# A change to a kernel

A Trainium2 kernel in raw Bass. Each change is traced through the code before it is run; then its result is given, and at the end why.

## The inputs

The reference program's inputs, by name, type and shape:

~~~text
x: float32 [1, 128, 256]
ctx_1024: float32 [1, 12544, 256]
mask_BxSxS2_bf0: bool [1, 128, 12544]
L0_xattn_Wq: float32 [256, 256]
L0_xattn_bq: float32 [256]
L0_xattn_Wk: float32 [256, 256]
L0_xattn_bk: float32 [256]
L0_xattn_Wv: float32 [256, 256]
L0_xattn_bv: float32 [256]
L0_attn_Wqvk: float32 [256, 768]
L0_attn_Wo: float32 [256, 256]
L0_ffn_w_gate: float32 [768, 256]
L0_ffn_w_up: float32 [768, 256]
L0_ffn_w_down: float32 [256, 768]
~~~

## The kernel

This version passes the check below. Parts that the changes do not touch are left out, as marked.

~~~python
import concourse.bass as bass
from concourse import mybir
from contextlib import ExitStack
H = 16
HD = 16
D = H * HD
Q = 128
SK = 12544
F = 768
P = 128
DC = D // P
KT = SK // P
T = 7
NB = KT // T
BK = T * P
HK = BK // 2
HT = H // DC
PR = H // 2
SLOTS = 3
SR = SLOTS * 2 * HD
VW = HD + 1
# ... lines 22 to 30 stand in the diff
FT = F // P
FH = F // 2
def perceiver_layer(nc: bass.Bass, x_d, ctx_d, maskn_d, maskt_d, wqn_d, wqr_d, bqn_d, bqr_d, wk_d, bk_d, wv_d, bv_d,
# ... lines 34 to 36 left out
    ALU, ACT, AX = mybir.AluOpType, mybir.ActivationFunctionType, mybir.AxisListType
# ... lines 38 to 40 left out
    with ExitStack() as stack_of_contexts:
        enter = stack_of_contexts.enter_context
        def sb(name, shape, dt=f32):
            return enter(nc.sbuf_tensor(name, shape, dt))
        def sem(name):
            return enter(nc.semaphore(name))
        early = sb("early", [P, 2 * DC * BK + 2 * BK + 2 * T * H * VW])
# ... lines 48 to 51 left out
        kf = early[:, o1:o1 + 2 * BK].rearrange("p (m k) -> p m k", m=2)
        o2 = o1 + 2 * BK
        v_new = early[:, o2:o2 + 2 * T * H * VW].rearrange("p (b t h w) -> p b t h w", b=2, t=T, h=H)
        WN = 3 * DC * F
        w_raw = early[:, 0:WN]
        late = early[:, WN:WN + 4096]
        k_hi = sb("k_hi", [P, 2, DC, BK], f32r)
        k_lo = sb("k_lo", [P, DC, BK], f32r)
        k_stack = sb("k_stack", [P, 2, PR, BK], f32r)
        ctx_parts = k_stack[:, 1, :, :].rearrange("p (b c l) k -> p b c l k", b=2, c=2)
# ... lines 62 to 68 stand in the diff
        q_pad = sb("q_pad", [P, H, Q], f32r)
        q_stack = sb("q_stack", [P, PR, 2, Q], f32r)
        wqr = sb("wqr", [P, DC * PR * SR])
# ... lines 72 to 75 left out
        wqvk = sb("wqvk", [P, DC, 3 * D])
        wo = sb("wo", [P, DC, D])
# ... lines 78 to 81 left out
        eye = sb("eye", [P, P])
        head_mask = sb("head_mask", [P, HT])
        pair_mask = sb("pair_mask", [P, 2])
# ... lines 85 to 89 left out
        zeros_b = sb("zeros_b", [P, 512], bf16)
        ones_c = sb("ones_c", [P, 1])
# ... lines 92 to 95 left out
        x1 = sb("x1", [P, D])
        x2 = sb("x2", [P, D])
        x3 = sb("x3", [P, D])
        xn = sb("xn", [P, D])
        xt = sb("xt", [P, DC, Q])
        block_max = sb("block_max", [P, 2, H])
        row_max = sb("row_max", [P, H])
        peak = sb("peak", [P, 2])
        stats = sb("stats", [P, 24])
        small = sb("small", [P, 16])
        flag_f = sb("flag_f", [P, 1])
# ... lines 107 to 116 stand in the diff
        ctx_in = sem("ctx_in")
        mask_in = [sem(f"mask_in{i}") for i in range(2)]
# ... lines 119 to 121 left out
        v_stored = [sem(f"v_stored{i}") for i in range(2)]
# ... lines 123 to 127 left out
        max_copied, run_taken = sem("max_copied"), sem("run_taken")
        k_projected, k_evacuated, v_projected, v_evacuated = (
            sem(n) for n in ("k_projected", "k_evacuated", "v_projected", "v_evacuated"))
# ... lines 131 to 133 left out
        scored, exp_done, prob_slots_free, sums_done = (
            sem(n) for n in ("scored", "exp_done", "prob_slots_free", "sums_done"))
        sqrt_asked, sqrt_done = sem("sqrt_asked"), sem("sqrt_done")
        q_ready, q_projected, q_copied, q_spread = sem("q_ready"), sem("q_projected"), sem("q_copied"), sem("q_spread")
        normed, transposed, transposed_copied = sem("normed"), sem("transposed"), sem("transposed_copied")
        flag_asked, flag_summed, flag_ready = sem("flag_asked"), sem("flag_summed"), sem("flag_ready")
        sums_copied, sums_turned = sem("sums_copied"), sem("sums_turned")
        weights_ready, weights_turned, weights_copied = sem("weights_ready"), sem("weights_turned"), sem("weights_copied")
        qk_projected, v2_projected, qk_copied, v2_copied = (
            sem(n) for n in ("qk_projected", "v2_projected", "qk_copied", "v2_copied"))
        self_scored, self_shifted, self_exp, probs_turned, probs_copied, self_attended = (
            sem(n) for n in ("self_scored", "self_shifted", "self_exp", "probs_turned", "probs_copied", "self_attended"))
        wv_ready, wv_turned, wv_copied, wo_done = sem("wv_ready"), sem("wv_turned"), sem("wv_copied"), sem("wo_done")
        peak_ready, peak_spread = sem("peak_ready"), sem("peak_spread")
        ffn_projected, gate_ready, sig_ready = sem("ffn_projected"), sem("gate_ready"), sem("sig_ready")
        o_ready, o_turned, o_copied, down_done, result_ready = (
            sem(n) for n in ("o_ready", "o_turned", "o_copied", "down_done", "result_ready"))
        dve_steps, act_steps = sem("dve_steps"), sem("act_steps")
        s_probs = middle[:, 0:H * Q].rearrange("p (h k) -> p h k", h=H)
        s_probs_t = middle[:, H * Q:2 * H * Q].rearrange("p (h q) -> p h q", h=H)
# ... lines 154 to 158 left out
        down_wt = wqr[:, 0:FT * D].rearrange("p (t o) -> p t o", t=FT)
        q2_pad = late[:, 0:H * Q].rearrange("p (h q) -> p h q", h=H)
        k2_t = late[:, H * Q:H * Q + DC * Q].rearrange("p (m k) -> p m k", m=DC)
        v2_sb = late[:, 2304:2304 + H * VW].rearrange("p (h w) -> p h w", h=H)
        sums_sb = late[:, 2688:3200]
# ... lines 164 to 166 left out
        qr = v_in[0:SR, 0:PR * Q].rearrange("p (a q) -> p a q", a=PR)
        qh = v_in[0:SR, PR * Q:2 * PR * Q].rearrange("p (a q) -> p a q", a=PR)
        hidden = late[:, 3 * F:4 * F]
        hidden_t = middle[:, 0:F].rearrange("p (t q) -> p t q", t=FT)
        block = enter(nc.Block())
        @block.sync
        def _(sp):
# ... lines 174 to 181 left out
            sp.dma_start(head_mask[:], headmask_d).then_inc(masks_in, 16)
            sp.dma_start(pair_mask[0:SR, :], pairmask_d).then_inc(masks_in, 16)
            sp.dma_start(causal[:], causal_d).then_inc(masks_in, 16)
            sp.dma_start(bk[:], bk_d).then_inc(bk_in, 16)
            sp.dma_start(wqr[:, :], wqr_d).then_inc(wqr_in, 16)
            sp.dma_start(mask_all.rearrange("p (b k) -> p b k", b=NB), maskn_d.rearrange("b p k -> p b k")).then_inc(mask_all_in, 16)
# ... lines 188 to 192 left out
            sp.dma_start(wqvk[:], wqvk_d).then_inc(attn_w_in, 16)
            sp.dma_start(wo[:], wo_d).then_inc(attn_w_in, 16)
# ... lines 195 to 198 left out
            def store(s, par):
                for m in range(DC):
                    sp.wait_ge(hi_ready, s * DC + m + 1)
# ... lines 202 to 208 stand in the diff
                store(i * 2 - 2, 0)
                load(i * 2 + 1, 1)
                store(i * 2 - 1, 1)
            def load_back(b, par):
                for m in range(DC):
                    for slot in range(SLOTS):
                        src = (k_lo_d if slot == 2 else k_hi_d)[b, m]
# ... lines 216 to 227 stand in the diff
                sp.wait_ge(v_stored[b], 16)
                load_back(b, b)
            store(NB - 1, 1)
            for m in range(DC):
                for par in range(2):
                    sp.wait_ge(hi_stored[par][m], 16 * NB // 2)
                sp.wait_ge(lo_stored[m], 16 * NB)
            for par in range(2):
                sp.wait_ge(v_stored[par], 16 * NB // 2)
            sp.wait_ge(lo_ready, NB * DC)
            sp.wait_ge(row_max_ready, NB + 1)
            sp.dma_start(up_raw, wup_d).then_inc(ffn_w_in, 16)
            sp.dma_start(gate_raw, wgate_d).then_inc(ffn_w_in, 16)
            sp.dma_start(down_raw, wdown_d).then_inc(ffn_w_in, 16)
# ... lines 242 to 248 stand in the diff
        def _(pool):
            fills = (early[:, o2:],
# ... lines 251 to 255 left out
            nc.gpsimd.memset(zeros_b[:], 0.0).then_inc(consts_set, 1)
            pool.wait_ge(consts_set, 4)
            def split_context(s, par):
                pool.wait_ge(ctx_hi_ready, s + 1)
                nc.gpsimd.tensor_tensor(ctx_lo[:, par].rearrange("p c k -> p (c k)"), ctx_t,
                                        ctx_hi[:, par].rearrange("p c k -> p (c k)").bitcast(f32),
                                        ALU.subtract).then_inc(ctx_split, 1)
            def split(s, par, first, last=False):
# ... lines 264 to 268 left out
                if not first:
                    pool.wait_ge(max_scored, (s - 1) * H)
# ... lines 271 to 277 stand in the diff
                                            ALU.mult).then_inc(hi_ready, 1)
                    pool.wait_ge(hi_ready, s * DC + m + 1)
                    if not (first and par == 0):
                        pool.wait_ge(lo_stored[m], s * 16)
                    nc.gpsimd.tensor_tensor(k_lo[:, m, :], kf[:, m, :], k_hi[:, par, m, :].bitcast(f32),
                                            ALU.subtract).then_inc(lo_ready, 1)
# ... lines 284 to 303 stand in the diff
                split(i * 2 + 1, 1, False)
# ... lines 305 to 311 stand in the diff
                pool.dma_start(mask_w[:, b, :], maskt_d[b]).then_inc(mask_t_in[b], 16)
            with pool.Fori(1, NB // 2) as i:
                for par in range(2):
                    pool.wait_ge(mask_cast, i * 2 + par + NB - 1)
                    pool.dma_start(mask_w[:, par, :], maskt_d[i * 2 + par]).then_inc(mask_t_in[par], 16)
        @block.scalar
        def _(act):
            steps = [0]
            def link(instruction):
                steps[0] += 1
                instruction.then_inc(act_steps, 1)
                act.wait_ge(act_steps, steps[0])
            def high_context(s, par):
                act.wait_ge(ctx_in, s * 16 + 16)
                nc.scalar.copy(ctx_hi[:, par].rearrange("p c k -> p (c k)"), ctx_t).then_inc(ctx_hi_ready, 1)
            act.wait_ge(sqrt_asked, 1)
            nc.scalar.activation(small[:, 1:2], small[:, 0:1], ACT.Sqrt).then_inc(sqrt_done, 1)
# ... lines 329 to 351 stand in the diff
                    act.wait_ge(max_scored, (s - 1) * H)
# ... lines 353 to 367 stand in the diff
            evacuate(1, 1, True)
            with act.Fori(1, NB // 2 - 1) as i:
# ... lines 370 to 373 left out
            for h in VIA_ACT:
                copy_scores(NB - 1, h)
            act.wait_ge(max_rows_ready, 1)
            nc.scalar.mul(q_stack[SR:SR + 1, 0:PR // 2, :, :].rearrange("p a b q -> p (a b q)"),
                          ps_a[SR:SR + 1, 0:2, :].rearrange("p a q -> p (a q)"), 1.0).then_inc(max_rows_set, 1)
            with act.Fori(0, NB // 2) as i:
                for u in range(2 * UNITS):
# ... lines 381 to 392 stand in the diff
            for n in range(3):
# ... lines 394 to 396 left out
            for g in range(4):
                act.wait_ge(self_shifted, g + 1)
                nc.scalar.activation(s_probs[:, 4 * g:4 * g + 4, :], s_probs[:, 4 * g:4 * g + 4, :], ACT.Exp,
                                     scale=1.0 / D ** 0.5).then_inc(self_exp, 1)
# ... lines 401 to 407 stand in the diff
            nc.scalar.activation(sig, gate_q, ACT.Sigmoid).then_inc(sig_ready, 1)
            act.wait_ge(result_ready, 1)
            act.dma_start(out_d, x3[:]).then_inc(out_stored, 16)
        @block.vector
        def _(dve):
            steps = [0]
            def link(instruction):
                steps[0] += 1
                instruction.then_inc(dve_steps, 1)
                dve.wait_ge(dve_steps, steps[0])
            def layernorm(src, nth):
                link(nc.vector.bn_stats(stats[:, 0:6], src))
                link(nc.vector.bn_aggr(stats[:, 8:10], stats[:, 0:6]))
                nc.vector.tensor_scalar(small[:, 0:1], stats[:, 9:10], 1e-5, None, ALU.add).then_inc(sqrt_asked, 1)
# ... lines 422 to 427 left out
            def copy_turned(nth, psum):
                dve.wait_ge(transposed, nth)
                nc.vector.tensor_copy(xt[:, :, :].rearrange("p c q -> p (c q)"), psum).then_inc(transposed_copied, 1)
# ... lines 431 to 442 left out
            dve.wait_ge(masks_in, 48)
            nc.vector.tensor_copy(causal_b[:], causal[:])
            dve.wait_ge(mask_all_in, 16)
            nc.vector.tensor_reduce(flag_f[:], mask_all, AX.X, ALU.max).then_inc(flag_asked, 1)
# ... lines 447 to 457 left out
            link(nc.vector.tensor_scalar(bqr[0:SR, :], bqr[0:SR, :], HD ** -0.5, None, ALU.mult))
# ... lines 459 to 483 stand in the diff
                nc.vector.tensor_tensor(row_max[:, 0:ND], row_max[:, 0:ND], block_max[:, par, 0:ND],
# ... lines 485 to 490 left out
            for tiles, at in ((run_early, ND), (run_late[:, :, :], ND + 2)):
                width = BK // 2
# ... lines 493 to 497 left out
            nc.vector.tensor_scalar(neg_max[:], row_max[:], -1.0, None, ALU.mult).then_inc(row_max_ready, 1)
            dve.wait_ge(max_rows_ready, 2)
            nc.vector.tensor_scalar(q_stack[SR:SR + 1, PR // 2:PR, :, :].rearrange("p a b q -> p (a b q)"),
                                    ps_a[SR:SR + 1, 2:4, :].rearrange("p a q -> p (a q)"), 1.0, None,
                                    ALU.mult).then_inc(max_rows_set, 1)
# ... lines 503 to 517 left out
            nc.vector.tensor_tensor(w_blocks, w_blocks, scale_b, ALU.mult).then_inc(weights_ready, 1)
            dve.wait_ge(bv_in, 16)
            link(nc.vector.tensor_tensor(x1[:], x0[:], bv[:], ALU.add))
            with dve.Fori(1, NB // 2) as i:
                for par in range(2):
                    cast_mask(par, i * 16 + 16, (i * 2 + par - 1) * UNITS)
# ... lines 524 to 539 stand in the diff
                    x3[:, m * Q:(m + 1) * Q].unsqueeze(1).to_broadcast([P, HT, Q]),
                    head_mask[:, :].unsqueeze(2).to_broadcast([P, HT, Q]), ALU.mult)
# ... lines 542 to 548 stand in the diff
                link(nc.vector.tensor_reduce(block_max[:, 0, 4 * g:4 * g + 4], scores, AX.X, ALU.max))
                nc.vector.tensor_tensor(s_probs[:, 4 * g:4 * g + 4, :], scores,
# ... lines 551 to 564 stand in the diff
                                                   AX.XY if len(view.shape) == 3 else AX.X, ALU.max, apply_absolute_value=True)
# ... lines 566 to 572 stand in the diff
            def quantise(dst, src, n):
                link(nc.vector.tensor_scalar(dst, src, small[:, 10 + n:11 + n], MAGIC, ALU.mult, ALU.add))
                link(nc.vector.tensor_scalar(dst, dst, MAGIC, 32767.0, ALU.subtract, ALU.min))
                return nc.vector.tensor_scalar(dst, dst, -32768.0, small[:, 8 + n:9 + n], ALU.max, ALU.mult)
# ... lines 577 to 583 stand in the diff
            quantise(gate_q.rearrange("p (n f) -> p n f", n=2), gate_ps, 1).then_inc(gate_ready, 1)
            link(quantise(up_q.rearrange("p (n f) -> p n f", n=2), up_ps, 0))
# ... lines 586 to 593 left out
            peaks([hidden], 4)
            quantise(hidden, hidden, 0).then_inc(o_ready, 1)
# ... lines 596 to 622 stand in the diff
                if work is None:
# ... lines 624 to 628 left out
            def score_for_max(s, par, h, masked):
                m = h // HT
                if h % HT == 0:
# ... lines 632 to 647 stand in the diff
                        last = nc.tensor.matmul(out, big_eye[:], mask_b[:, par, n * HK:(n + 1) * HK], start=False, stop=True)
# ... lines 649 to 670 left out
            for slot in range(H):
# ... lines 672 to 679 stand in the diff
                pe.wait_ge(q_ready, 1)
                pe.wait_ge(q_copied, 1)
# ... lines 682 to 692 left out
                pe.wait_ge(row_max_ready, NB + 1)
                columns = [h for h in range(H) if h not in VIA_ACT] + list(VIA_ACT)
                for h in range(H):
                    last = nc.tensor.matmul(ps_a[SR:SR + 1, h // 4, (h % 4) * Q:(h % 4 + 1) * Q], neg_max[:, columns.index(h):columns.index(h) + 1], eye_b[:],
# ... lines 697 to 726 stand in the diff
                    pe.wait_ge(stack_in[par], (b - par) * 48 + 96)
                    if masked:
                        pe.wait_ge(mask_cast, b + NB + 1)
                def two_blocks(i, final):
                    for u in range(2 * UNITS):
                        n = i * (2 * UNITS) + u
                        pe.wait_ge(exp_done, n + 1)
                        if not (final and u >= 2 * UNITS - 2):
                            nxt = (u + 2) % (2 * UNITS)
                            if nxt == 0:
# ... lines 737 to 759 stand in the diff
            tiles += [(down_raw, o, t) for t in range(FT) for o in range(DC)]
            for n, (raw, t, c) in enumerate(tiles):
# ... lines 762 to 785 stand in the diff
                for k in range(4):
# ... lines 787 to 789 left out
                nc.tensor.matmul(ps_a[:, g, :], big_eye[:], causal_b[:, :].unsqueeze(1).to_broadcast([P, 4, Q]),
                                 start=False, stop=True, skip_group_check=True).then_inc(self_scored, 1)
            pe.wait_ge(weights_copied, 9)
            pe.wait_ge(v2_copied, 1)
            def attend_self(g):
# ... lines 795 to 801 stand in the diff
                pe.wait_ge(self_exp, g + 1)
# ... lines 803 to 824 stand in the diff
            turn_rows(3)
# ... lines 826 to 832 left out
            spread_peaks(3, 1)
# ... lines 834 to 846 stand in the diff
    import numpy as np
# ... lines 848 to 889 left out
~~~

## The check

Each version is built for the chip and then run in the instruction-level simulator with its race detector on. The run must end, and the outputs must be finite and agree with the reference within bounds. A version can fail by a data race, a semaphore race, a deadlock, NaN or inf, wrong values, a read of memory that it has not written, or a refusal by the build. The simulator fills memory that was never written with NaN and refuses most reads of bytes that still belong to an earlier tile.

## Change 1, to the kernel above

~~~diff
--- before.py
+++ after.py
@@ -22,9 +22,15 @@
 VIA_ACT = (1, 4, 6, 9, 11, 14)
 NA = len(VIA_ACT)
 ND = H - NA
-UNITS = 2 * T
-PROJECTIONS = (("k", 0, 0), ("v", 0), ("k", 0, 1), ("v", 1), ("v", 2), None, ("k", 1, 0), ("v", 3), None,
-               ("k", 1, 1), ("v", 4), None, ("v", 5), None, ("v", 6), None)
+BUFFER = tuple(h % 3 for h in range(H - 1)) + (1,)
+UP = 6
+GROUPS = [range(g, min(g + UP, T * PR)) for g in range(0, T * PR, UP)]
+UNITS = len(GROUPS)
+SLOTS_P = 4
+V_TILES = [range(t, min(t + 2, T)) for t in range(0, T, 2)]
+NV = len(V_TILES)
+PROJECTIONS = (("k", 0, 0), None, ("v", 0), None, ("k", 0, 1), None, ("v", 1), None,
+               ("k", 1, 0), None, ("v", 2), None, ("k", 1, 1), None, ("v", 3), None)
 MAGIC = 12582912.0
 BIG = -float(2 ** 60)
 BLOCK = 32
@@ -62,7 +68,7 @@
         ctx_hi, ctx_lo = ctx_parts[:, :, 0], ctx_parts[:, :, 1]
         middle = sb("middle", [P, 4 * 8 * Q])
         mask_all = middle[:, 0:SK // 4].bitcast(i32)
-        probs = middle[:, :].rearrange("p (s n) -> p s n", s=4)
+        probs = [area[:, n * UP * 2 * Q:(n + 1) * UP * 2 * Q] for area in (middle, late) for n in range(2)]
         v_in = sb("v_in", [P, 2 * T * H * VW])
         v_ring = v_in[:, :].rearrange("p (b t h w) -> p b t h w", b=2, t=T, h=H)
         w_kv = v_in[:, 2 * PR * Q:2 * PR * Q + 2 * DC * D]
@@ -107,10 +113,12 @@
         flag_i = sb("flag_i", [1, 1], i32)
         w_scale = sb("w_scale", [P, WN // BLOCK])
         w_rec = sb("w_rec", [P, WN // BLOCK])
-        ps_a = enter(nc.psum_tensor("ps_a", [P, 4, 512], f32))
-        ps_k = enter(nc.psum_tensor("ps_k", [P, 2, 512], f32))
-        ps_v = enter(nc.psum_tensor("ps_v", [P, 2, 512], f32))
-        attended = ps_k[:, 0, :]
+        ps_a = enter(nc.psum_tensor("ps_a", [P, 6, 512], f32))
+        ps_k = enter(nc.psum_tensor("ps_k", [P, 512], f32))
+        ps_v = enter(nc.psum_tensor("ps_v", [P, 512], f32))
+        attended = ps_k[:, :]
+        ps_x = ps_a[:, 4, :]
+        turn_banks = (ps_v[:, :], ps_a[:, 5, :])
         x_in, eye_in, wqn_in, wqr_in, bq_in, masks_in = (sem(n) for n in ("x_in", "eye_in", "wqn_in", "wqr_in", "bq_in", "masks_in"))
         wkv_in, bk_in, bv_in, mask_all_in, attn_w_in, ffn_w_in = (
             sem(n) for n in ("wkv_in", "bk_in", "bv_in", "mask_all_in", "attn_w_in", "ffn_w_in"))
@@ -202,7 +210,7 @@
                     sp.dma_start(k_hi_d[s, m], k_hi[:, par, m, :].bitcast(f32)).then_inc(hi_stored[par][m], 16)
                     sp.wait_ge(lo_ready, s * DC + m + 1)
                     sp.dma_start(k_lo_d[s, m], k_lo[:, m, :].bitcast(f32)).then_inc(lo_stored[m], 16)
-                sp.wait_ge(v_evacuated, s * T + T)
+                sp.wait_ge(v_evacuated, s * NV + NV)
                 sp.dma_start(v_d[s], v_new[:, par].rearrange("p t h w -> p (t h w)")).then_inc(v_stored[par], 16)
             with sp.Fori(1, NB // 2) as i:
                 load(i * 2, 0)
@@ -216,12 +224,12 @@
                         sp.dma_start(k_stack[slot * 32:slot * 32 + 32, par, m * PR // 2:(m + 1) * PR // 2, :].bitcast(f32),
                                      src.rearrange("(p r) k -> r p k", r=2 * HD)).then_inc(stack_in[par], 16)
                 sp.dma_start(v_in[:, par * T * H * VW:(par + 1) * T * H * VW], v_d[b]).then_inc(v_back[par], 16)
-            sp.wait_ge(q_spread, 6)
+            sp.wait_ge(q_spread, 1)
             sp.wait_ge(w_split, 1)
             for b in range(2):
                 if b == 1:
                     store(NB - 2, 0)
-                    sp.wait_ge(v_projected, NB * T)
+                    sp.wait_ge(v_projected, NB * NV)
                 for m in range(DC):
                     sp.wait_ge(hi_stored[b][m], 16)
                     sp.wait_ge(lo_stored[m], 16 * (b + 1))
@@ -242,7 +250,7 @@
             with sp.Fori(1, NB // 2) as i:
                 for par in range(2):
                     b = i * 2 + par
-                    sp.wait_ge(prob_slots_free, (b - 1) * UNITS + 4)
+                    sp.wait_ge(prob_slots_free, (b - 1) * UNITS + SLOTS_P)
                     load_back(b, par)
             sp.wait_ge(out_stored, 16)
         @block.gpsimd
@@ -271,7 +279,7 @@
                 for m in range(DC):
                     if m or last:
                         pool.wait_ge(lo_ready, s * DC + m)
-                    pool.wait_ge(k_evacuated, s * DC + m + 1)
+                    pool.wait_ge(k_evacuated, (s * DC + m + 1) * 2)
                     if not first:
                         pool.wait_ge(hi_stored[par][m], (s - par) * 8)
                     nc.gpsimd.tensor_tensor(k_hi[:, par, m, :], kf[:, m, :], ones_c[:, 0:1].to_broadcast([P, BK]),
@@ -284,20 +292,6 @@
             split_context(0, 0)
             pool.wait_ge(ctx_split, 1)
             split(0, 0, True)
-            spreads = [0]
-            def spread(instruction):
-                spreads[0] += 1
-                instruction.then_inc(q_spread, 1)
-                pool.wait_ge(q_spread, spreads[0])
-            pool.wait_ge(q_copied, 1)
-            pool.wait_ge(masks_in, 48)
-            for ab in range(2):
-                spread(nc.gpsimd.tensor_scalar(q_stack[0:SR, :, ab, :], qr, pair_mask[0:SR, ab:ab + 1], None, ALU.mult))
-            lo = slice(32, 64)
-            for ab in range(2):
-                spread(nc.gpsimd.tensor_scalar(qh[lo], qr[lo], pair_mask[lo, ab:ab + 1], None, ALU.mult))
-                spread(nc.gpsimd.tensor_tensor(q_stack[lo, :, ab, :], qh[lo], q_stack[lo, :, ab, :].bitcast(f32),
-                                               ALU.subtract))
             split(1, 1, True)
             with pool.Fori(1, NB // 2 - 1) as i:
                 split(i * 2, 0, False)
@@ -305,7 +299,7 @@
             split(NB - 2, 0, False)
             split(NB - 1, 1, False, last=True)
             pool.wait_ge(lo_ready, NB * DC)
-            pool.wait_ge(v_projected, NB * T)
+            pool.wait_ge(v_projected, NB * NV)
             nc.gpsimd.memset(k_stack[SR:SR + 1, 1, :, :].bitcast(f32), 1.0).then_inc(consts_set, 1)
             pool.wait_ge(mask_cast, NB)
             for b in range(2):
@@ -329,23 +323,25 @@
             high_context(0, 0)
             act.wait_ge(bk_in, 16)
             act.wait_ge(consts_set, 1)
-            def evacuate_keys(s, m, first):
-                act.wait_ge(k_projected, s * DC + m + 1)
-                if not first:
+            def evacuate_keys(s, m, n, first):
+                act.wait_ge(k_projected, (s * DC + m) * 2 + n + 1)
+                if not first and n == 0:
                     act.wait_ge(lo_ready, (s - 1) * DC + m + 1)
-                nc.scalar.activation(kf[:, m, :].rearrange("p (n k) -> p n k", n=2), ps_k[:, :, 0:HK], ACT.Identity,
+                nc.scalar.activation(kf[:, m, n * HK:(n + 1) * HK], ps_k[:, 0:HK], ACT.Identity,
                                      bias=bk[:, m:m + 1]).then_inc(k_evacuated, 1)
-            def evacuate_values(s, par, t):
-                act.wait_ge(v_projected, s * T + t + 1)
-                nc.scalar.copy(v_new[:, par, t, :, 0:HD],
-                               ps_v[:, (par + t) % 2, 0:D].rearrange("p (h d) -> p h d", h=H)).then_inc(v_evacuated, 1)
+            def evacuate_values(s, par, k):
+                act.wait_ge(v_projected, s * NV + k + 1)
+                tiles = V_TILES[k]
+                nc.scalar.copy(v_new[:, par, tiles[0]:tiles[-1] + 1, :, 0:HD],
+                               ps_v[:, 0:len(tiles) * D].rearrange("p (t h d) -> p t h d", t=len(tiles), h=H)
+                               ).then_inc(v_evacuated, 1)
             def copy_scores(s, h):
                 k = VIA_ACT.index(h)
                 act.wait_ge(max_scored, s * H + h + 1)
                 if not (isinstance(s, int) and s == 0 and k < 2):
                     act.wait_ge(run_taken, s * NA + k - 1)
                 nc.scalar.copy(staged[:, k % 2, :].rearrange("p (n k) -> p n k", n=2),
-                               ps_a[:, 2 * (h % 2):2 * (h % 2) + 2, 0:HK]).then_inc(max_copied, 1)
+                               ps_a[:, 2 * BUFFER[h]:2 * BUFFER[h] + 2, 0:HK]).then_inc(max_copied, 1)
             def evacuate(s, par, first, last=False):
                 act.wait_ge(mask_in[par], (s - par) * 8 + 16)
                 if not first:
@@ -353,15 +349,15 @@
                 nc.scalar.copy(mask_b[:, par, :], mask_u[:, par, :]).then_inc(mask_cast, 1)
                 if not last:
                     if not (first and par == 0):
-                        act.wait_ge(v_projected, s * T)
+                        act.wait_ge(v_projected, s * NV)
                     high_context(s + 1, 1 - par)
                 if not first:
                     act.wait_ge(v_stored[par], (s - par) * 8)
                 for slot, work in enumerate(PROJECTIONS):
                     if work and work[0] == "v":
                         evacuate_values(s, par, work[1])
-                    if work and work[0] == "k" and work[2] == 1:
-                        evacuate_keys(s, work[1], first and par == 0)
+                    if work and work[0] == "k":
+                        evacuate_keys(s, work[1], work[2], first and par == 0)
                     if slot in VIA_ACT and not (first and par == 0):
                         copy_scores(s - 1, slot)
             evacuate(0, 0, True)
@@ -381,12 +377,13 @@
                     n = i * 2 * UNITS + u
                     act.wait_ge(scored, n + 1)
                     act.wait_ge(prob_slots_free, n + 1)
-                    half = u % 2
-                    nc.scalar.activation(probs[:, u % 4, :], ps_a[:, 2 * half:2 * half + 2, :].rearrange("p a n -> p (a n)"),
+                    width = len(GROUPS[u % UNITS]) * 2 * Q
+                    nc.scalar.activation(probs[u % SLOTS_P][:, 0:width],
+                                         ps_a[:, 3 * (u % 2):3 * (u % 2) + 3, :].rearrange("p a n -> p (a n)")[:, 0:width],
                                          ACT.Exp).then_inc(exp_done, 1)
             def copy_weights(n, dst):
                 act.wait_ge(weights_turned, n + 1)
-                nc.scalar.copy(dst, ps_v[:, n % 2, :]).then_inc(weights_copied, 1)
+                nc.scalar.copy(dst, turn_banks[n % 2]).then_inc(weights_copied, 1)
             flat_wt = v_in[:, 0:2 * DC * F]
             for n in range(6):
                 copy_weights(n, flat_wt[:, n * 512:(n + 1) * 512])
@@ -401,7 +398,7 @@
             for g in range(4):
                 act.wait_ge(probs_turned, g + 1)
                 nc.scalar.copy(s_probs_t[:, 4 * g:4 * g + 4, :].rearrange("p h q -> p (h q)"),
-                               ps_v[:, g % 2, :]).then_inc(probs_copied, 1)
+                               turn_banks[g % 2]).then_inc(probs_copied, 1)
             act.wait_ge(sqrt_asked, 3)
             nc.scalar.activation(small[:, 1:2], small[:, 0:1], ACT.Sqrt).then_inc(sqrt_done, 1)
             act.wait_ge(gate_ready, 1)
@@ -459,25 +456,34 @@
             nc.vector.scalar_tensor_tensor(qr, ps_a[0:SR, 2:4, :].rearrange("p a (b q) -> p (a b) q", q=Q), HD ** -0.5,
                                            bqr[0:SR, :].unsqueeze(2).to_broadcast([SR, PR, Q]), ALU.mult,
                                            ALU.add).then_inc(q_copied, 1)
+            dve.wait_ge(q_copied, 1)
+            for ab in range(2):
+                link(nc.vector.tensor_scalar(q_stack[0:SR, :, ab, :], qr, pair_mask[0:SR, ab:ab + 1], None, ALU.mult))
+            lo = slice(32, 64)
+            for ab in range(2):
+                link(nc.vector.tensor_scalar(qh[lo], qr[lo], pair_mask[lo, ab:ab + 1], None, ALU.mult))
+                last = nc.vector.tensor_tensor(q_stack[lo, :, ab, :], qh[lo], q_stack[lo, :, ab, :].bitcast(f32), ALU.subtract)
+                if ab == 0:
+                    link(last)
+            last.then_inc(q_spread, 1)
             nc.vector.memset(row_max[:], -3.0e38)
             for tile in (run_early, run_late[:, :, :]):
                 nc.vector.memset(tile, -3.0e38)
             dve.wait_ge(flag_summed, 1)
-            nc.vector.tensor_scalar(flag_i[0:1, 0:1], ps_v[0:1, 1, 0:1], 0.0, None, ALU.is_gt).then_inc(flag_ready, 1)
+            nc.vector.tensor_scalar(flag_i[0:1, 0:1], ps_v[0:1, 0:1], 0.0, None, ALU.is_gt).then_inc(flag_ready, 1)
             def running(h):
                 k = VIA_ACT.index(h)
                 return run_early[:, k, :] if k < 2 else run_late[:, k - 2, :]
             def maxima(s, par):
                 taken = 0
                 for h in range(H):
-                    half = h % 2
                     if h in VIA_ACT:
                         k = VIA_ACT.index(h)
                         dve.wait_ge(max_copied, s * NA + k + 1)
                         nc.vector.tensor_tensor(running(h), running(h), staged[:, k % 2, :], ALU.max).then_inc(run_taken, 1)
                         continue
                     dve.wait_ge(max_scored, s * H + h + 1)
-                    nc.vector.tensor_reduce(block_max[:, par, taken:taken + 1], ps_a[:, 2 * half:2 * half + 2, 0:HK],
+                    nc.vector.tensor_reduce(block_max[:, par, taken:taken + 1], ps_a[:, 2 * BUFFER[h]:2 * BUFFER[h] + 2, 0:HK],
                                             AX.XY, ALU.max).then_inc(max_taken, 1)
                     taken += 1
                 dve.wait_ge(max_taken, s * ND + ND)
@@ -524,16 +530,16 @@
             dve.wait_ge(sums_done, 1)
             nc.vector.tensor_copy(sums_sb, attended).then_inc(sums_copied, 1)
             dve.wait_ge(sums_turned, 1)
-            turned = ps_k[:, 1, :].rearrange("p (h r) -> p h r", r=32)
+            turned = ps_x.rearrange("p (h r) -> p h r", r=32)
             link(nc.vector.reciprocal(stats[:, 0:H], turned[:, :, HD]))
             link(nc.vector.tensor_tensor(xn[:, :].rearrange("p (h d) -> p h d", h=H), turned[:, :, 0:HD],
                                          stats[:, 0:H].unsqueeze(2).to_broadcast([P, H, HD]), ALU.mult))
             link(nc.vector.tensor_tensor(x1[:], x1[:], xn[:], ALU.add))
             layernorm(x1[:], 2).then_inc(normed, 1)
-            copy_turned(2, ps_k[:, 0, 0:D])
+            copy_turned(2, ps_k[:, 0:D])
             dve.wait_ge(qk_projected, 1)
-            nc.vector.tensor_copy(x3[:], ps_k[:, 1, 0:D])
-            link(nc.vector.tensor_copy(k2_t.rearrange("p m k -> p (m k)"), ps_k[:, 1, D:2 * D]))
+            nc.vector.tensor_copy(x3[:], ps_x[:, 0:D])
+            link(nc.vector.tensor_copy(k2_t.rearrange("p m k -> p (m k)"), ps_x[:, D:2 * D]))
             for m in range(DC):
                 last = nc.vector.tensor_tensor(
                     q2_pad[:, m * HT:(m + 1) * HT, :],
@@ -542,7 +548,7 @@
             last.then_inc(qk_copied, 1)
             dve.wait_ge(v2_projected, 1)
             nc.vector.memset(v2_sb[:, :, HD:VW], 1.0)
-            nc.vector.tensor_copy(v2_sb[:, :, 0:HD], ps_k[:, 0, D:2 * D].rearrange("p (h d) -> p h d", h=H)).then_inc(v2_copied, 1)
+            nc.vector.tensor_copy(v2_sb[:, :, 0:HD], ps_k[:, D:2 * D].rearrange("p (h d) -> p h d", h=H)).then_inc(v2_copied, 1)
             for g in range(4):
                 dve.wait_ge(self_scored, g + 1)
                 scores = ps_a[:, g, :].rearrange("p (h k) -> p h k", h=4)
@@ -551,14 +557,14 @@
                                         block_max[:, 0, 4 * g:4 * g + 4].unsqueeze(2).to_broadcast([P, 4, Q]),
                                         ALU.subtract).then_inc(self_shifted, 1)
             dve.wait_ge(self_attended, 1)
-            summed = ps_k[:, 1, 0:H * VW].rearrange("p (h w) -> p h w", h=H)
+            summed = ps_x[:, 0:H * VW].rearrange("p (h w) -> p h w", h=H)
             link(nc.vector.reciprocal(stats[:, 0:H], summed[:, :, HD]))
             nc.vector.tensor_tensor(xn[:, :].rearrange("p (h d) -> p h d", h=H), summed[:, :, 0:HD],
                                     stats[:, 0:H].unsqueeze(2).to_broadcast([P, H, HD]), ALU.mult).then_inc(wv_ready, 1)
             dve.wait_ge(wv_turned, 1)
-            nc.vector.tensor_copy(xt[:, :, :].rearrange("p c q -> p (c q)"), ps_k[:, 0, 0:D]).then_inc(wv_copied, 1)
+            nc.vector.tensor_copy(xt[:, :, :].rearrange("p c q -> p (c q)"), ps_k[:, 0:D]).then_inc(wv_copied, 1)
             dve.wait_ge(wo_done, 1)
-            link(nc.vector.tensor_tensor(x2[:], ps_k[:, 1, 0:D], x1[:], ALU.add))
+            link(nc.vector.tensor_tensor(x2[:], ps_x[:, 0:D], x1[:], ALU.add))
             def peaks(views, nth):
                 for n, view in enumerate(views):
                     last = nc.vector.tensor_reduce(peak[:, n:n + 1], view,
@@ -566,7 +572,7 @@
                 last.then_inc(peak_ready, 1)
                 dve.wait_ge(peak_spread, nth)
                 link(nc.vector.tensor_reduce(small[:, 8:8 + len(views)],
-                                             ps_k[:, 1, 0:len(views) * P].rearrange("p (n k) -> p n k", k=P), AX.X, ALU.max))
+                                             ps_x[:, 0:len(views) * P].rearrange("p (n k) -> p n k", k=P), AX.X, ALU.max))
                 link(nc.vector.tensor_scalar(small[:, 8:8 + len(views)], small[:, 8:8 + len(views)], 1.0 / 32767.0, 1e-12,
                                              ALU.mult, ALU.max))
                 link(nc.vector.reciprocal(small[:, 10:10 + len(views)], small[:, 8:8 + len(views)]))
@@ -577,7 +583,7 @@
             link(layernorm(x2[:], 3))
             peaks([xn[:]], 1)
             quantise(xn[:], xn[:], 0).then_inc(normed, 1)
-            copy_turned(3, ps_k[:, 0, 0:D])
+            copy_turned(3, ps_k[:, 0:D])
             dve.wait_ge(ffn_projected, 1)
             up_ps, gate_ps = ps_a[:, 0:2, 0:FH], ps_a[:, 2:4, 0:FH]
             peaks([up_ps, gate_ps], 2)
@@ -596,27 +602,27 @@
             for n in range(2):
                 dve.wait_ge(o_turned, n + 1)
                 nc.vector.tensor_copy(hidden_t[:, 3 * n:3 * n + 3, :].rearrange("p t q -> p (t q)"),
-                                      ps_v[:, n, 0:3 * Q]).then_inc(o_copied, 1)
+                                      turn_banks[n][:, 0:3 * Q]).then_inc(o_copied, 1)
             dve.wait_ge(down_done, 1)
-            nc.vector.tensor_tensor(x3[:], ps_k[:, 0, 0:D], x2[:], ALU.add).then_inc(result_ready, 1)
+            nc.vector.tensor_tensor(x3[:], ps_k[:, 0:D], x2[:], ALU.add).then_inc(result_ready, 1)
         @block.tensor
         def _(pe):
             part_pairs = ((w_hi, ctx_hi), (w_hi, ctx_lo), (w_lo, ctx_hi))
             terms = [(w, part, c) for w, part in part_pairs for c in range(DC)]
             def project_keys(s, par, m, n):
-                if n == 0 and not (isinstance(s, int) and s == 0 and m == 0):
-                    pe.wait_ge(k_evacuated, s * DC + m)
+                if not (isinstance(s, int) and s == 0 and m == 0 and n == 0):
+                    pe.wait_ge(k_evacuated, (s * DC + m) * 2 + n)
                 for k, (w, part, c) in enumerate(terms):
-                    last = nc.tensor.matmul(ps_k[:, n, 0:HK], w[:, 0, c, m * P:(m + 1) * P],
+                    last = nc.tensor.matmul(ps_k[:, 0:HK], w[:, 0, c, m * P:(m + 1) * P],
                                             part[:, par, c, n * HK:(n + 1) * HK], start=(k == 0), stop=(k == len(terms) - 1))
-                if n == 1:
-                    last.then_inc(k_projected, 1)
-            def project_values(s, par, t):
-                if not (isinstance(s, int) and s == 0 and t < 2):
-                    pe.wait_ge(v_evacuated, s * T + t - 1)
-                for k, (w, part, c) in enumerate(terms):
-                    last = nc.tensor.matmul(ps_v[:, (par + t) % 2, 0:D], part[:, par, c, t * P:(t + 1) * P],
-                                            w[:, 1, c, :], start=(k == 0), stop=(k == len(terms) - 1))
+                last.then_inc(k_projected, 1)
+            def project_values(s, par, k):
+                if not (isinstance(s, int) and s == 0 and k == 0):
+                    pe.wait_ge(v_evacuated, s * NV + k)
+                for n, t in enumerate(V_TILES[k]):
+                    for j, (w, part, c) in enumerate(terms):
+                        last = nc.tensor.matmul(ps_v[:, n * D:(n + 1) * D], part[:, par, c, t * P:(t + 1) * P],
+                                                w[:, 1, c, :], start=(j == 0), stop=(j == len(terms) - 1))
                 last.then_inc(v_projected, 1)
             def project(s, par, slot):
                 work = PROJECTIONS[slot]
@@ -632,16 +638,17 @@
                     pe.wait_ge(hi_ready, s * DC + m + 1)
                 if h == 0 and masked:
                     pe.wait_ge(mask_cast, s + 1)
-                before = (h - 2) % H
-                back = (2 if h < 2 else 0) // 2
-                if not (isinstance(s, int) and s == 0 and h < 2):
+                earlier = [a for a in range(h) if BUFFER[a] == BUFFER[h]]
+                before = earlier[-1] if earlier else max(a for a in range(H) if BUFFER[a] == BUFFER[h])
+                back = 0 if earlier else 1
+                if not (isinstance(s, int) and s == 0 and back):
                     if before in VIA_ACT:
                         pe.wait_ge(max_copied, (s - back) * NA + VIA_ACT.index(before) + 1)
                     else:
                         rank = before - sum(a < before for a in VIA_ACT)
                         pe.wait_ge(max_taken, (s - back) * ND + rank + 1)
                 for n in range(2):
-                    out = ps_a[:, 2 * (h % 2) + n, 0:HK]
+                    out = ps_a[:, 2 * BUFFER[h] + n, 0:HK]
                     last = nc.tensor.matmul(out, q_pad[:, h, :], k_hi[:, par, m, n * HK:(n + 1) * HK],
                                             start=True, stop=not masked)
                     if masked:
@@ -672,8 +679,8 @@
                 project(0, 0, slot)
             pe.wait_ge(flag_asked, 1)
             pe.wait_ge(consts_set, 4)
-            pe.wait_ge(v_evacuated, T)
-            nc.tensor.matmul(ps_v[0:1, 1, 0:1], flag_f[:], ones_c[:], start=True, stop=True).then_inc(flag_summed, 1)
+            pe.wait_ge(v_evacuated, NV)
+            nc.tensor.matmul(ps_v[0:1, 0:1], flag_f[:], ones_c[:], start=True, stop=True).then_inc(flag_summed, 1)
             pe.wait_ge(flag_ready, 1)
             masked_flag = pe.value_load(flag_i[0:1, 0:1], min_val=0, max_val=1)
             def attend(masked):
@@ -697,30 +704,31 @@
                                             start=True, stop=True)
                     if h % HT == HT - 1:
                         last.then_inc(max_rows_ready, 1)
-                pe.wait_ge(k_evacuated, NB * DC)
+                pe.wait_ge(k_evacuated, NB * DC * 2)
                 nc.tensor.matmul(attended, zeros_b[:, 0:P], zeros_b[:], start=True, stop=True,
-                                 skip_group_check=True).then_inc(prob_slots_free, 4)
+                                 skip_group_check=True).then_inc(prob_slots_free, SLOTS_P)
                 pe.wait_ge(max_rows_set, 2)
-                pe.wait_ge(q_spread, 6)
+                pe.wait_ge(q_spread, 1)
                 pe.wait_ge(consts_set, 5)
-                def score(b_par, t, half):
-                    for a in range(4):
-                        bank = 2 * half + a // 2
-                        last = nc.tensor.matmul(ps_a[:, bank, (a % 2) * 2 * Q:(a % 2 + 1) * 2 * Q],
-                                                k_stack[0:SR + 1, b_par, 4 * half + a, t * P:(t + 1) * P],
-                                                q_stack[0:SR + 1, 4 * half + a, :, :].rearrange("p b q -> p (b q)"),
-                                                start=(a % 2 == 0), stop=(a % 2 == 1) and not masked, skip_group_check=True)
-                        if masked and a % 2 == 1:
+                def score(b_par, u):
+                    for k, g in enumerate(GROUPS[u]):
+                        t, a = divmod(g, PR)
+                        bank = 3 * (u % 2) + k // 2
+                        last = nc.tensor.matmul(ps_a[:, bank, (k % 2) * 2 * Q:(k % 2 + 1) * 2 * Q],
+                                                k_stack[0:SR + 1, b_par, a, t * P:(t + 1) * P],
+                                                q_stack[0:SR + 1, a, :, :].rearrange("p b q -> p (b q)"),
+                                                start=(k % 2 == 0), stop=(k % 2 == 1) and not masked, skip_group_check=True)
+                        if masked and k % 2 == 1:
                             last = nc.tensor.matmul(ps_a[:, bank, :], big_eye[:],
                                                     mask_b[:, b_par, t * P:(t + 1) * P].unsqueeze(1).to_broadcast([P, 4, Q]),
                                                     start=False, stop=True, skip_group_check=True)
                     last.then_inc(scored, 1)
-                def add_up(b_par, t, half, slot):
-                    for k in range(8):
-                        h = 8 * half + k
+                def add_up(b_par, u, slot):
+                    for k in range(2 * len(GROUPS[u])):
+                        t, h = divmod(2 * GROUPS[u][0] + k, H)
                         j, c = h % 4, h // 4
                         last = nc.tensor.matmul(attended[32 * j:32 * j + VW, c * Q:(c + 1) * Q], v_ring[:, b_par, t, h, :],
-                                                probs[:, slot, k * Q:(k + 1) * Q], start=False, stop=False,
+                                                probs[slot][:, k * Q:(k + 1) * Q], start=False, stop=False,
                                                 skip_group_check=True)
                     last.then_inc(prob_slots_free, 1)
                 def arrive(b, par):
@@ -737,23 +745,23 @@
                                 arrive(i * 2 + 2, 0)
                             if nxt == UNITS:
                                 arrive(i * 2 + 1, 1)
-                            score(nxt // UNITS, nxt % UNITS // 2, nxt % 2)
+                            score(nxt // UNITS, nxt % UNITS)
                         if u % UNITS == 0:
                             pe.wait_ge(v_back[u // UNITS], i * 16 + 16)
-                        add_up(u // UNITS, u % UNITS // 2, u % 2, u % 4)
+                        add_up(u // UNITS, u % UNITS, u % SLOTS_P)
                 arrive(0, 0)
-                score(0, 0, 0)
-                score(0, 0, 1)
+                score(0, 0)
+                score(0, 1)
                 with pe.Fori(0, NB // 2 - 1) as i:
                     two_blocks(i, False)
                 two_blocks(NB // 2 - 1, True)
             for masked in (False, True):
                 with pe.If(masked_flag == int(masked)):
                     attend(masked)
-            nc.tensor.matmul(ps_v[0:1, 0, 0:1], zeros_b[:, 0:1], zeros_b[:, 0:1], start=True, stop=True).then_inc(sums_done, 1)
+            nc.tensor.matmul(ps_v[0:1, 0:1], zeros_b[:, 0:1], zeros_b[:, 0:1], start=True, stop=True).then_inc(sums_done, 1)
             pe.wait_ge(sums_copied, 1)
             for c in range(4):
-                last = nc.tensor.transpose(ps_k[:, 1, c * P:(c + 1) * P], sums_sb[:, c * P:(c + 1) * P], eye[:])
+                last = nc.tensor.transpose(ps_x[:, c * P:(c + 1) * P], sums_sb[:, c * P:(c + 1) * P], eye[:])
             last.then_inc(sums_turned, 1)
             pe.wait_ge(weights_ready, 1)
             tiles = [(raw, t, c) for raw in (up_raw, gate_raw) for c in range(DC) for t in range(FT)]
@@ -762,24 +770,24 @@
                 group = n // 4
                 if n % 4 == 0 and group >= 2:
                     pe.wait_ge(weights_copied, group - 1)
-                last = nc.tensor.transpose(ps_v[:, group % 2, (n % 4) * P:(n % 4 + 1) * P], raw[:, t, c * P:(c + 1) * P], eye[:])
+                last = nc.tensor.transpose(turn_banks[group % 2][:, (n % 4) * P:(n % 4 + 1) * P], raw[:, t, c * P:(c + 1) * P], eye[:])
                 if n % 4 == 3:
                     last.then_inc(weights_turned, 1)
             def turn_rows(nth):
                 pe.wait_ge(normed, nth)
                 for c in range(DC):
-                    last = nc.tensor.transpose(ps_k[:, 0, c * Q:(c + 1) * Q], xn[:, c * P:(c + 1) * P], eye[:])
+                    last = nc.tensor.transpose(ps_k[:, c * Q:(c + 1) * Q], xn[:, c * P:(c + 1) * P], eye[:])
                 last.then_inc(transposed, 1)
                 pe.wait_ge(transposed_copied, nth)
             turn_rows(2)
             pe.wait_ge(attn_w_in, 32)
             for n, at in enumerate((0, P, 2 * D, 2 * D + P)):
                 for c in range(DC):
-                    last = nc.tensor.matmul(ps_k[:, 1, n * Q:(n + 1) * Q], wqvk[:, c, at:at + P], xt[:, c, :],
+                    last = nc.tensor.matmul(ps_x[:, n * Q:(n + 1) * Q], wqvk[:, c, at:at + P], xt[:, c, :],
                                             start=(c == 0), stop=(c == DC - 1))
             last.then_inc(qk_projected, 1)
             for c in range(DC):
-                last = nc.tensor.matmul(ps_k[:, 0, D:2 * D], xt[:, c, :], wqvk[:, c, D:2 * D], start=(c == 0), stop=(c == DC - 1))
+                last = nc.tensor.matmul(ps_k[:, D:2 * D], xt[:, c, :], wqvk[:, c, D:2 * D], start=(c == 0), stop=(c == DC - 1))
             last.then_inc(v2_projected, 1)
             pe.wait_ge(qk_copied, 1)
             for g in range(4):
@@ -795,7 +803,7 @@
                 pe.wait_ge(probs_copied, g + 1)
                 for k in range(4):
                     h = 4 * g + k
-                    last = nc.tensor.matmul(ps_k[:, 1, h * VW:(h + 1) * VW], s_probs_t[:, h, :], v2_sb[:, h, :],
+                    last = nc.tensor.matmul(ps_x[:, h * VW:(h + 1) * VW], s_probs_t[:, h, :], v2_sb[:, h, :],
                                             start=True, stop=True, skip_group_check=True)
                 return last
             for g in range(4):
@@ -803,22 +811,22 @@
                 if g >= 2:
                     attend_self(g - 2)
                 for k in range(4):
-                    last = nc.tensor.transpose(ps_v[:, g % 2, k * P:(k + 1) * P], s_probs[:, 4 * g + k, :], eye[:])
+                    last = nc.tensor.transpose(turn_banks[g % 2][:, k * P:(k + 1) * P], s_probs[:, 4 * g + k, :], eye[:])
                 last.then_inc(probs_turned, 1)
             attend_self(2)
             attend_self(3).then_inc(self_attended, 1)
             pe.wait_ge(wv_ready, 1)
             for c in range(DC):
-                last = nc.tensor.transpose(ps_k[:, 0, c * Q:(c + 1) * Q], xn[:, c * P:(c + 1) * P], eye[:])
+                last = nc.tensor.transpose(ps_k[:, c * Q:(c + 1) * Q], xn[:, c * P:(c + 1) * P], eye[:])
             last.then_inc(wv_turned, 1)
             pe.wait_ge(wv_copied, 1)
             for c in range(DC):
-                last = nc.tensor.matmul(ps_k[:, 1, 0:D], xt[:, c, :], wo[:, c, :], start=(c == 0), stop=(c == DC - 1))
+                last = nc.tensor.matmul(ps_x[:, 0:D], xt[:, c, :], wo[:, c, :], start=(c == 0), stop=(c == DC - 1))
             last.then_inc(wo_done, 1)
             def spread_peaks(nth, count):
                 pe.wait_ge(peak_ready, nth)
                 for n in range(count):
-                    last = nc.tensor.matmul(ps_k[:, 1, n * P:(n + 1) * P], peak[:, n:n + 1].to_broadcast([P, P]), eye[:],
+                    last = nc.tensor.matmul(ps_x[:, n * P:(n + 1) * P], peak[:, n:n + 1].to_broadcast([P, P]), eye[:],
                                             start=True, stop=True)
                 last.then_inc(peak_spread, 1)
             spread_peaks(1, 1)
@@ -834,13 +842,13 @@
             spread_peaks(4, 1)
             pe.wait_ge(o_ready, 1)
             for t in range(FT):
-                last = nc.tensor.transpose(ps_v[:, t // 3, (t % 3) * Q:(t % 3 + 1) * Q], hidden[:, t * P:(t + 1) * P], eye[:])
+                last = nc.tensor.transpose(turn_banks[t // 3][:, (t % 3) * Q:(t % 3 + 1) * Q], hidden[:, t * P:(t + 1) * P], eye[:])
                 if t % 3 == 2:
                     last.then_inc(o_turned, 1)
             for t in range(FT):
                 if t % 3 == 0:
                     pe.wait_ge(o_copied, t // 3 + 1)
-                last = nc.tensor.matmul(ps_k[:, 0, 0:D], hidden_t[:, t, :], down_wt[:, t, :], start=(t == 0), stop=(t == FT - 1))
+                last = nc.tensor.matmul(ps_k[:, 0:D], hidden_t[:, t, :], down_wt[:, t, :], start=(t == 0), stop=(t == FT - 1))
             last.then_inc(down_done, 1)
 def kernel(x, ctx_1024, mask_BxSxS2_bf0, L0_xattn_Wq, L0_xattn_bq, L0_xattn_Wk, L0_xattn_bk, L0_xattn_Wv, L0_xattn_bv,
            L0_attn_Wqvk, L0_attn_Wo, L0_ffn_w_gate, L0_ffn_w_up, L0_ffn_w_down):
~~~

### Trace

1. Inventory, in diff order.
- Constants: BUFFER, GROUPS, UNITS 14→10, V_TILES, PROJECTIONS.
- `probs`: four 1536-column areas, two in `middle`, two in `late`.
- PSUM: `ps_a` 6 banks, `ps_k` 1, `ps_v` 1; `ps_x` is bank 4, `turn_banks` is `ps_v` and bank 5.
- SP: `v_evacuated`, `q_spread`, `v_projected` and `prob_slots_free` counts.
- Pool: `k_evacuated` doubled; query spreading moves to Vector.
- ACT: per-half key copies, two-tile value copies, 3-bank exp, turn copies.
- Vector: spread, flag, maxima and `ps_x` readers.
- PE: projections, max scores, `score`, `add_up`, tail on `ps_x` and `turn_banks`.

2. Constants. T*PR = 56, so GROUPS has nine groups of 6 and one of 2 (54, 55); UNITS = 10, NV = 4. PSUM totals 6+1+1 = 8 banks, the whole 16 KiB per partition.

3. Key projection. PE waits `k_evacuated >= (s*DC+m)*2+n`: at s=0, m=0, n=1 this is 1, and the last trip (13,1,1) is 55. ACT waits `(s*DC+m)*2+n+1`, and Pool waits `(s*DC+m+1)*2`, both halves. ACT waits `lo_ready` only at n=0, which already covers Pool's read of both halves of that m. Closed.

4. Values. Tile groups are (0,1),(2,3),(4,5),(6). PE waits `s*NV+k`, so the bank is drained before each reuse. Does the second tile's `start=True` damage the first? It clears bits, not data, over the bank (the Trainium skill, PSUM page), and the first tile's sum is finished. ACT's order follows the same PROJECTIONS list. Closed.

5. Max scores. BUFFER is 0,1,2,...,0 (h=12),1 (13),2 (14),1 (15). h=15 finds 13 as its earlier user. In the next block h=0 finds 12, h=1 finds 15 and h=2 finds 14, each with back=1. ACT and Vector read the same BUFFER banks. Closed.

6. Query spread on Vector. `masks_in` 48 was awaited earlier on this queue, and `q_copied` is awaited before `qr` is read. The tensor_scalar steps and the first subtraction are linked, so the second write of `qh` follows its first reader. The last subtraction raises `q_spread` to 1, which SP and PE await. Closed.

7. Attention scores. Bank = 3*(u%2)+k//2. Group sizes are even and begin at even g, so a pair shares one t and the mask matmul fits. `add_up` at u=1 has 2*6 = 12 and divmod(12+k, 16) crosses to t=1 at k=4, matching the scores. At u=9 the width is 512. PE waits `exp_done >= n+1` before scoring u+2 into the same half. Since 20 % 4 = 0, slots continue across trips. `load_back(2)` waits 10+4 = 14, so all ten add_ups of block 0 are done. Closed.

8. Where do the new slots live? `late = early[:, WN:WN + 4096]`, WN = 3*2*768 = 4608. Slot 2 is early 4608..6144 and slot 3 is 6144..7680. `early` has 3584+1792+3808 = 9184 columns, and `v_new` takes 3808 from o2. The line defining o1 is left out, but the size sum and `fills = (early[:, o2:]` put `v_new` in the tail: 5376..9184, with par 0 at 5376..7280 and par 1 at 7280..9184. `kf` is then 3584..5376. Slot 2 overlaps `kf` and `v_new` par 0; slot 3 overlaps both parities.

9. Is `kf` free before exp unit 2? Pool waits `lo_ready, NB * DC` before its fifth `consts_set` increment, and PE waits `consts_set, 5` before any score. ACT exp follows `scored`. Closed for `kf`.

10. Is `v_new` free? Its last readers are the DMAs `sp.dma_start(v_d[s], v_new...)` for blocks 12 and 13, completing on `v_stored[0]` and `v_stored[1]` at 7*16 = 112. ACT's waits before exp unit 2 are `scored >= 3` and `prob_slots_free >= 3`. ACT's earlier wait in `evacuate(13, 1)` is `v_stored[1] >= 12*8 = 96`, which covers block 11; for block 12 it is 96, covering block 10.

11. Does PE bring the final stores transitively? `arrive(0, 0)` waits `stack_in[0] >= 96`, from `load_back(0, 0)`, which SP issues before `store(NB - 2, 0)` and `store(NB - 1, 1)`. `v_back[0] >= 16` comes from the same load. `arrive(1, 1)` falls at u=8, and even that load only awaits `v_stored[1] >= 16`. `row_max_ready`, `max_rows_set`, `q_spread` and `consts_set` descend from Vector, ACT and Pool computation; their printed lines await no final store.

12. SP does wait `v_stored[par], 16 * NB // 2`, but this follows those issues and protects the FFN weight loads. Formerly `late` was written after attention, behind `ffn_w_in` through the Vector weight work. The new exp writes at u=2 and u=3 of trip 0 precede that chain. The DMA page of the Trainium skill makes the full completion semaphore the evidence that a DMA has finished; being issued is not enough. So block 12's store read of 5376..7280 is unordered with ACT's slots 2 and 3, and block 13's read of 7280..9184 with slot 3. A finding, subject only to left-out waits in unchanged sections.

13. Tail. `ps_x` in bank 4 is written after all `exp_done` waits. `turn_banks` readers and writers alternate by `weights_copied` and `probs_copied`. Slots in `late` have been consumed by `add_up` before `sums_done`, and `sums_sb` is written after that. Closed.

14. Weighing. Counts, PSUM reuse and indices hold. The weak point is ACT's exp output in `late` against the last value stores: no semaphore path appears. In time the stores may well finish first, so wrong values are less likely than a race report. The forecast is a data race; the remaining doubt is a wait in the omitted lines.

Verdict before the run: it fails with a data race (chance of passing: 23 in 100).

### Result

The version failed with a data race.

~~~text
RaceCondition: Single-core race (core 0)
WRITE(early) without proper synchronization with prior op READ(early) that updates v_stored0 to 112, but this WRITE only waited on v_stored0 >= 96. The prior op is SDMA packets on HWDGE queue of SP (qSPDynamicHW) engines 0,1,2,3,4,5,6,7,8,9,10,11,12,13,14,15 (#115 on engine 0).
Prior Instruction I-197 :  SP DMACopy wait:S[v_evacuated]>=52 out=[dt.float32@v_scratch_set+2924544:[[1904, 128], [1, 1904]]] in=[dt.float32@early_set+5376:[[9184, 128], [1, 1904]]] queue=qSPDynamicHW mode=Copy oob_is_err=True cce_op=AluOpType.bypass single_packet=False ant_dge_precooked=True  update:S[v_stored0]+=16
Current Instruction I-901 : ACT Activation wait:S[prob_slots_free]>=R[Activation_tmp_897] out=[dt.float32@early_set+4608:[[9184, 128], [1, 1536]]] in=[dt.float32@ps_a_set:[[3072, 128], [1, 1536]], 0, 1, 0] func=ActivationFunctionType.Exp  update:S[exp_done]++1
~~~

## Trying a fix

Steps 10 to 12 found it. I-197, block 12's store, reads `early` from 5376 and raises `v_stored0` to 112; I-901, exp unit 2, writes 4608..6144 having waited only for 96. ACT needs 112 on both parities, since slot 3 also meets block 13's source.

~~~diff
--- before.py
+++ after.py
@@ -373,4 +373,6 @@
             nc.scalar.mul(q_stack[SR:SR + 1, 0:PR // 2, :, :].rearrange("p a b q -> p (a b q)"),
                           ps_a[SR:SR + 1, 0:2, :].rearrange("p a q -> p (a q)"), 1.0).then_inc(max_rows_set, 1)
+            for par in range(2):
+                act.wait_ge(v_stored[par], 16 * NB // 2)
             with act.Fori(0, NB // 2) as i:
                 for u in range(2 * UNITS):
~~~

Seven stores per parity bring each semaphore to exactly 112, so both final DMA reads are complete before any exp output enters `late`. SP issues both stores after waits met by projection, splitting and query spreading, none of which needs an exp, so no deadlock cycle is visible. What remains is a second race that the first hid, perhaps through a left-out alias of `late` or in the rebanked tail; this weighs moderately. Chance of passing: 84 in 100.

The patched version passed the check.

The run confirms that the build, the race check and the outputs hold with 112 awaited on both parities, and that no deadlock follows; it was not made on a chip. The message of the failed run shows that the full wait on `v_stored[0]` was missing; no run shows whether the wait on `v_stored[1]` was needed as well. The patch cures the fault and keeps the change. It gives up some overlap: units 0 and 1 write `middle`, yet they wait too. The wait could stand at `u == 2`. That no wait before the stores needs an exp rests for `w_split` on left-out lines.

## Why change 1 failed

The deciding rule is on the DMA page of the Trainium skill: once a DMA's full completion increment has arrived, its data has landed, so its reads are over too. A count that an earlier DMA already reached shows nothing about it.

Before the change all four probability slots lay in `middle`, so no exp touched `v_new`. The printed users of `late` come after attention. SP issues the loads of blocks 2 to 13, which attention's later trips await, only after its full `v_stored` waits, so those users were ordered behind the stores. A second path may run through `ffn_w_in` and left-out Vector lines.

A chip has the same missing order. If the exp overtook the DMA, probabilities would enter `v_d[12]` and be read back as values. Whether the timing ever allows it is not run.

The trace in hindsight. The forecast was right, and steps 8 and 10 to 12 decided it.

One remark in step 12 is wrong, though the finding does not rest on it. SP's wait for `v_stored` stands before the FFN weight loads but does not protect their memory, since `w_raw` ends at column 4608 and `v_new` begins at 5376. Through the later loads and attention it guards the printed old users of `late`.

Step 8 inferred `o1` without its line, and the printed offset settles that. Step 12's "behind `ffn_w_in`" leans on left-out Vector lines. Its doubt about an unseen wait is settled for block 12. Its second pair, block 13's store against slot 3, is not named by the message. It is likely real from the printed lines, and the patched version closes it with the same wait on `v_stored[1]`.

To carry over. When a change places a new compute output in an aliased area, list the DMAs that may still read that area and check that each is ordered before the write, most plainly by a wait for its full completion count, made by the writing engine or passed on to it by another. A wait on an earlier store, or on a load issued before the last store, does not cover that last store.
